# Demodulated linear layer and tanh recurrence, each added as a residual

A Trainium2 kernel in raw Bass, and a series of changes to it. Each change is traced through the code, then its result is given.

The kernel walks 512 tokens of 4 sequences in 16 blocks of 32 steps, with two 128-feature halves on the partitions. At each step the tensor engine multiplies a seven-step window of `h_t` by `wh_sb` into two of the four `z` banks (one per half, by even or odd step), of which only the newest four columns matter, and the scalar engine applies tanh back into `h_t`. The same step loop carries the next block's transpose of `x`, the product of the scaled `x` with `w0_sb` in `lin_ps` and that of `x2` with `wx_sb` in `input_ps`, while `stream_zeros` fills spare time with matmuls into `idle_ps`. The vector engine scales `x`, forms `x2`, seeds the `z` banks with input product plus bias, and adds the states into `sum_t`. Counting semaphores such as `z_seeded`, `z_ready`, `h_ready`, `lin_summed` and `x2_ready` order the engines, and the sync queue moves tokens in and results out.

## The reference

~~~python
import numpy as np
import jax
import jax.numpy as jnp
def _softmax(x, axis=-1):
    return jax.nn.softmax(x, axis=axis)
def _gelu(x):
    return jax.nn.gelu(x, approximate=True)
def _silu(x):
    return jax.nn.silu(x)
def _sigmoid(x):
    return jax.nn.sigmoid(x)
def _layernorm(x, axis=-1, eps=1e-05):
    m = jnp.mean(x, axis=axis, keepdims=True)
    v = jnp.var(x, axis=axis, keepdims=True)
    return (x - m) / jnp.sqrt(v + eps)
def _scatter_add(tgt, idx, src, axis=0):
    return tgt.at[idx].add(src)
def _segment_sum(src, seg, n):
    return jax.ops.segment_sum(src, seg, n)
kernel_name = 'mk_cond_resid_d2_seqx_r4_fd4b69'
def setup_inputs(seed: int=0):
    np.random.seed(seed)
    _w = jnp.asarray
    def _rec_inputs():
        import jax
        import jax.numpy as jnp
        _rk = jax.random.key(seed)
        x = -0.000125 + 0.9999 * jax.random.normal(jax.random.fold_in(_rk, 1), (4, 512, 256), jnp.float32)
        _lenS = 512 - jax.random.randint(jax.random.fold_in(_rk, 7), (4,), 0, max(1, 512 // 4) + 1, jnp.int32)
        _lenS2 = 512 - jax.random.randint(jax.random.fold_in(_rk, 8), (4,), 0, max(1, 512 // 4) + 1, jnp.int32)
        cond_1024 = 0.00513981 + 1.0024 * jax.random.normal(jax.random.fold_in(_rk, 11), (4, 256), jnp.float32)
        return (x, cond_1024)
    x, cond_1024 = _rec_inputs()
    def _L0_cond_setup():
        import jax, jax.numpy as jnp
        import numpy as np
        IN_FEATURES = 256
        OUT_FEATURES = 256
        BATCH = 32
        SEQ = 256
        EPS = 1e-08
        key = jax.random.key(seed)
        k1, k2, k3 = jax.random.split(key, 3)
        Efou = jax.random.normal(k1, (BATCH, SEQ, IN_FEATURES), dtype=jnp.float32)
        y = jax.random.normal(k2, (BATCH, IN_FEATURES), dtype=jnp.float32)
        weight = jax.random.normal(k3, (IN_FEATURES, OUT_FEATURES), dtype=jnp.float32)
        return {'Efou': Efou, 'y': y, 'weight': weight}
    _L0_cond_all = _L0_cond_setup()
    _L0_cond_in = {k: v for k, v in _L0_cond_all.items() if k in ('weight',)}
    del _L0_cond_all
    def _L1_cond_setup():
        import jax, jax.numpy as jnp
        import numpy as np
        N, T, D, H = (128, 128, 256, 256)
        key = jax.random.key(seed)
        k1, k2, k3, k4 = jax.random.split(key, 4)
        x = jax.random.normal(k1, (N, T, D), dtype=jnp.float32)
        h0 = jax.random.normal(k2, (N, H), dtype=jnp.float32)
        Wx = jax.random.normal(k3, (D, H), dtype=jnp.float32) / np.sqrt(D)
        Wh = jax.random.normal(k4, (H, H), dtype=jnp.float32) / np.sqrt(H)
        b = jnp.zeros((H,), dtype=jnp.float32)
        return {'x': x, 'h0': h0, 'Wx': Wx, 'Wh': Wh, 'b': b}
    _L1_cond_all = _L1_cond_setup()
    _L1_cond_in = {k: v for k, v in _L1_cond_all.items() if k in ('Wx', 'Wh', 'b')}
    del _L1_cond_all
    return {'x': x, 'cond_1024': cond_1024, 'L0_cond_weight': _L0_cond_in['weight'], 'L1_cond_Wx': _L1_cond_in['Wx'], 'L1_cond_Wh': _L1_cond_in['Wh'], 'L1_cond_b': _L1_cond_in['b']}
def reference(x, cond_1024, L0_cond_weight, L1_cond_Wx, L1_cond_Wh, L1_cond_b):
    import jax
    import jax.numpy as jnp
    def _L0_cond_ref(Efou, y, weight):
        import jax, jax.numpy as jnp
        import numpy as np
        IN_FEATURES = 256
        OUT_FEATURES = 256
        BATCH = 32
        SEQ = 256
        EPS = 1e-08
        scale = 1.0 / np.sqrt(np.float32(weight.shape[0]))
        ys = y * scale
        d = jax.lax.rsqrt(jnp.einsum('bi,io->bo', ys * ys, weight * weight) + EPS)
        out = jnp.einsum('bsi,io->bso', Efou * ys[:, None, :], weight) * d[:, None, :]
        return out
    def _L1_cond_ref(x, h0, Wx, Wh, b):
        import jax, jax.numpy as jnp
        import numpy as np
        N, T, D, H = (128, 128, 256, 256)
        xp = jnp.einsum('ntd,dh->nth', x, Wx) + b
        def step(prev_h, xp_t):
            next_h = jnp.tanh(xp_t + prev_h @ Wh)
            return (next_h, next_h)
        _, hs = jax.lax.scan(step, h0, jnp.swapaxes(xp, 0, 1))
        return jnp.swapaxes(hs, 0, 1)
    x = x + _L0_cond_ref(x, cond_1024, L0_cond_weight)
    x = x + _L1_cond_ref(x, cond_1024, L1_cond_Wx, L1_cond_Wh, L1_cond_b)
    return x
_drawn_inputs = setup_inputs
def setup_inputs(seed=0):
    import zlib
    import numpy as np
    out = dict(_drawn_inputs(seed))
    spreads = {'L1_cond_b': (0.0, 0.1)}
    factors = {}
    for name, (base, spread) in spreads.items():
        noise = np.random.default_rng([zlib.crc32(name.encode()), seed]).standard_normal(out[name].shape)
        drawn = base * np.exp(spread * noise) if base else spread * noise
        out[name] = jnp.asarray(drawn.astype(out[name].dtype))
    for name, factor in factors.items():
        out[name] = (out[name] * factor).astype(out[name].dtype)
    return out
~~~

## The kernel

This version passes the check below.

~~~python
from contextlib import ExitStack
import concourse.bass as bass
from concourse import mybir
F32 = mybir.dt.float32
BF16 = mybir.dt.bfloat16
ALU = mybir.AluOpType
ACT = mybir.ActivationFunctionType
P = 128
Q = 32
QUADS = P // Q
BANK = 512
EPS = 1e-8
DMA = 16
WINDOW = 7
FILL = {0: (704, 448, 192), 1: (384, 128)}
X_TRANSPOSE = 0
X_COPY = 1
LINEAR = 3
OUT_TRANSPOSE = 14
OUT_COPY, OUT_FREE = 15, 30
INPUT = 15
SEED_TAIL = (1, 2)
SEED_HEAD = (27, 28)
def build_cond_residual_rnn(nc, x, cond, w0, wx, wh, bias, out):
    B, T, D = x.shape
    HALVES = D // P
    L = P // B
    BLOCKS = T // L
    HL = L // 2
    PAD = (WINDOW - 1) * B
    SLOTS = L // 2
    assert HALVES == 2 and D == HALVES * P and T == BLOCKS * L and L % 4 == 0 and BLOCKS >= 4
    assert SEED_HEAD[0] // 2 + 1 - (WINDOW - 1) >= SLOTS // 2
    ctx = ExitStack()
    with ctx:
        def sb(name, shape, dtype=F32):
            return ctx.enter_context(nc.sbuf_tensor(name, shape, dtype))
        def bank(name):
            return ctx.enter_context(nc.psum_tensor(name, [P, BANK], F32))
        def sem(name):
            return ctx.enter_context(nc.semaphore(name))
        w0_sb = sb("w0_sb", [P, HALVES, D])
        wx_sb = sb("wx_sb", [P, HALVES, D])
        wh_sb = sb("wh_sb", [P, HALVES, D])
        w0_sq = sb("w0_sq", [P, HALVES, D])
        bias_rows = sb("bias_rows", [HALVES, P])
        bias_t = sb("bias_t", [P, HALVES])
        ident = sb("ident", [P, P])
        zeros = sb("zeros", [P, BANK], BF16)
        cond_rows = sb("cond_rows", [B, D])
        ys = sb("ys", [P, HALVES, B])
        ys_sq = sb("ys_sq", [P, HALVES, B])
        energy = sb("energy", [P, HALVES, B])
        minus_half = sb("minus_half", [P, HALVES, B])
        demod = sb("demod", [P, HALVES, B])
        tanh_probe = sb("tanh_probe", [1, 1])
        x_rows = sb("x_rows", [P, 2, D])
        x_t = sb("x_t", [P, HALVES, B, L])
        xs_t = sb("xs_t", [P, HALVES, B, L])
        lin_t = sb("lin_t", [P, HALVES, B, L])
        x2_next = sb("x2_next", [P, HALVES, B, L])
        x2_now = sb("x2_now", [P, HALVES, B, L])
        h_t = sb("h_t", [P, HALVES, PAD + L * B])
        sum_t = sb("sum_t", [P, HALVES, B, L])
        out_rows = sb("out_rows", [P, D])
        z = [[bank(f"z{half}_{parity}") for parity in ("even", "odd")] for half in range(HALVES)]
        rows_ps = bank("rows_ps")
        lin_ps = bank("lin_ps")
        input_ps = bank("input_ps")
        idle_ps = bank("idle_ps")
        xt_ps, out_ps = rows_ps[:, 0:D], rows_ps[:, D:2 * D]
        cond_ps = lin_ps[:, 0:HALVES * B]
        bias_ps = lin_ps[:, HALVES * B:HALVES * (B + 1)]
        energy_ps = input_ps[:, 0:HALVES * B]
        cond_loaded = sem("cond_loaded")
        w0_loaded = sem("w0_loaded")
        wx_loaded = sem("wx_loaded")
        wh_loaded = sem("wh_loaded")
        bias_loaded = sem("bias_loaded")
        x_first_loaded = sem("x_first_loaded")
        x_loaded = sem("x_loaded")
        zeros_set = sem("zeros_set")
        h_padded = sem("h_padded")
        ident_zeroed = sem("ident_zeroed")
        ident_ready = sem("ident_ready")
        minus_half_set = sem("minus_half_set")
        tanh_loaded = sem("tanh_loaded")
        cond_transposed = sem("cond_transposed")
        bias_ready = sem("bias_ready")
        ys_ready = sem("ys_ready")
        ys_sq_ready = sem("ys_sq_ready")
        w0_sq_ready = sem("w0_sq_ready")
        energy_summed = sem("energy_summed")
        energy_ready = sem("energy_ready")
        demod_ready = sem("demod_ready")
        z_opened = sem("z_opened")
        z_ready = [sem("z0_ready"), sem("z1_ready")]
        h_ready = [sem("h0_ready"), sem("h1_ready")]
        z_seeded = sem("z_seeded")
        x_transposed = sem("x_transposed")
        x_t_ready = sem("x_t_ready")
        xs_ready = sem("xs_ready")
        lin_summed = sem("lin_summed")
        lin_ready = sem("lin_ready")
        x2_ready = sem("x2_ready")
        x2_kept = sem("x2_kept")
        input_summed = sem("input_summed")
        sum_ready = sem("sum_ready")
        out_transposed = sem("out_transposed")
        out_rows_ready = sem("out_rows_ready")
        out_stored = sem("out_stored")
        def blocks(engine, block):
            block(0, True, False)
            with nc.Fori(1, BLOCKS - 1, engines=(engine.engine,), hint_back_edge=True) as i:
                block(i, False, False)
            block(BLOCKS - 1, False, True)
        def token_rows(dram, t0):
            return dram[:, bass.ds(t0, L), :]
        def split_rows(w):
            return w.rearrange("(k p) n -> p k n", p=P)
        block_ctx = ctx.enter_context(nc.Block())
        @block_ctx.sync
        def _(sp):
            sp.dma_start(cond_rows[:], cond).then_inc(cond_loaded, DMA)
            sp.dma_start(x_rows[:, 1, :], token_rows(x, 0)).then_inc(x_first_loaded, DMA)
            sp.dma_start(bias_rows[:], bias.rearrange("(h p) -> h p", p=P)).then_inc(bias_loaded, DMA)
            sp.dma_start(x_rows[:, 0, :], token_rows(x, L)).then_inc(x_loaded, DMA)
            def load(i):
                sp.wait_ge(x_transposed, i + 2)
                sp.dma_start(x_rows[:, 0, :], token_rows(x, (i + 2) * L)).then_inc(x_loaded, DMA)
            def store(i):
                sp.wait_ge(out_rows_ready, i + 1)
                sp.dma_start(token_rows(out, i * L), out_rows[:]).then_inc(out_stored, DMA)
            load(0)
            with sp.Fori(1, BLOCKS - 2) as i:
                load(i)
                store(i - 1)
            for i in range(BLOCKS - 3, BLOCKS):
                store(i)
            sp.wait_ge(out_stored, DMA * BLOCKS)
        @block_ctx.gpsimd
        def _(pool):
            nc.gpsimd.memset(ident[:], 0.0).then_inc(ident_zeroed, 1)
            nc.gpsimd.memset(minus_half[:], -0.5).then_inc(minus_half_set, 1)
            pool.wait_ge(ident_zeroed, 1)
            nc.gpsimd.affine_select(out=ident[:], in_=ident[:], compare_op=ALU.not_equal, fill=1.0,
                                    base=0, pattern=[[-1, P]], channel_multiplier=1).then_inc(ident_ready, 1)
            nc.gpsimd.memset(h_t[:, :, 0:PAD], 0.0).then_inc(h_padded, 1)
            nc.gpsimd.memset(h_t[:, :, (L - 1) * B:PAD + (L - 1) * B], 0.0).then_inc(h_padded, 1)
            pool.dma_start(wh_sb[:], split_rows(wh)).then_inc(wh_loaded, DMA)
            pool.wait_ge(minus_half_set, 1)
            pool.wait_ge(energy_ready, 1)
            nc.gpsimd.tensor_tensor(demod[:], energy[:], minus_half[:], ALU.pow).then_inc(demod_ready, 1)
        @block_ctx.tensor
        def _(pe):
            def stream_zeros(columns):
                while columns > 0:
                    n = min(columns, BANK)
                    nc.tensor.matmul(idle_ps[0:Q, 0:n], zeros[:, 0:Q], zeros[:, 0:n], start=True, stop=True,
                                     tile_position=(0, 0))
                    columns -= n
            def transpose_x(slot):
                for k in range(HALVES):
                    last = nc.tensor.transpose(xt_ps[:, k * P:(k + 1) * P], x_rows[:, slot, k * P:(k + 1) * P],
                                               ident[:])
                last.then_inc(x_transposed, 1)
            def transpose_out():
                for half in range(HALVES):
                    last = nc.tensor.transpose(out_ps[:, half * P:(half + 1) * P],
                                               sum_t[:, half].rearrange("p b t -> p (b t)"), ident[:])
                last.then_inc(out_transposed, 1)
            def by_tiles(dst, weights, half, moving, **flags):
                for q in range(QUADS):
                    at = half * P + Q * q
                    last = nc.tensor.matmul(dst[Q * q:Q * (q + 1), :], weights[:, at:at + Q], moving,
                                            tile_position=(0, Q * q), **flags)
                return last
            def product_pieces(dst, weights, tokens):
                pieces = [(half, b, k) for half in range(HALVES) for b in range(B) for k in range(HALVES)]
                def piece(n):
                    half, b, k = pieces[n]
                    at = half * P + b * L
                    return by_tiles(dst[:, at:at + L], weights[:, k], half, tokens[:, k, b],
                                    start=(k == 0), stop=(k == HALVES - 1))
                return [lambda n=n: piece(n) for n in range(len(pieces))]
            linear = product_pieces(lin_ps, w0_sb, xs_t)
            inputs = product_pieces(input_ps, wx_sb, x2_next)
            def spread(pieces, step):
                plan, at = {}, 0
                while at < len(pieces):
                    plan[step] = pieces[at:at + (2 if step % 2 == 0 else 1)]
                    at += len(plan[step])
                    step += 1
                return plan
            linear_at, inputs_at = spread(linear, LINEAR), spread(inputs, INPUT)
            assert max(linear_at) < OUT_TRANSPOSE < INPUT and max(inputs_at) < SEED_HEAD[0]
            pe.wait_ge(zeros_set, 1)
            for half in range(HALVES):
                for parity in range(2):
                    for q in range(QUADS):
                        last = nc.tensor.matmul(z[half][parity][Q * q:Q * (q + 1), 0:PAD + SLOTS * B], zeros[:, 0:Q],
                                                zeros[:, 0:PAD + SLOTS * B], start=True, stop=True,
                                                tile_position=(0, Q * q))
            last.then_inc(z_opened, 1)
            pe.wait_ge(ident_ready, 1)
            pe.wait_ge(cond_loaded, DMA)
            for k in range(HALVES):
                last = nc.tensor.transpose(cond_ps[:, k * B:(k + 1) * B], cond_rows[:, k * P:(k + 1) * P],
                                           ident[0:B, 0:B])
            last.then_inc(cond_transposed, 1)
            pe.wait_ge(x_first_loaded, DMA)
            transpose_x(1)
            stream_zeros(1536)
            pe.wait_ge(ys_sq_ready, 1)
            pe.wait_ge(w0_sq_ready, 1)
            for half in range(HALVES):
                for k in range(HALVES):
                    last = by_tiles(energy_ps[:, half * B:(half + 1) * B], w0_sq[:, k], half, ys_sq[:, k],
                                    start=(k == 0), stop=(k == HALVES - 1))
            last.then_inc(energy_summed, 1)
            pe.wait_ge(bias_loaded, DMA)
            nc.tensor.transpose(bias_ps, bias_rows[:], ident[0:HALVES, 0:HALVES]).then_inc(cond_transposed, 1)
            stream_zeros(1024)
            pe.wait_ge(bias_ready, 1)
            pe.wait_ge(xs_ready, 1)
            for piece in linear:
                last = piece()
            last.then_inc(lin_summed, 1)
            stream_zeros(3072)
            pe.wait_ge(wx_loaded, DMA)
            pe.wait_ge(x2_ready, 1)
            for piece in inputs:
                last = piece()
            last.then_inc(input_summed, 1)
            pe.wait_ge(wh_loaded, DMA)
            pe.wait_ge(h_padded, 2)
            stream_zeros(1024)
            pe.wait_ge(z_seeded, 2)
            ORDERS = ([(0, 0), (0, 1), (1, 0), (1, 1)], [(0, 0), (1, 0), (0, 1), (1, 1)])
            def block(i, first, last_block):
                for s in range(L):
                    if s in (SEED_TAIL[0] + 1, SEED_TAIL[1] + 1):
                        pe.wait_ge(z_seeded, 4 * i + 3 + SEED_TAIL.index(s - 1))
                    if not last_block and s in (SEED_HEAD[0] + 1, SEED_HEAD[1] + 1):
                        pe.wait_ge(z_seeded, 4 * i + 5 + SEED_HEAD.index(s - 1))
                    h_end = PAD + B * ((s - 1) % L + 1)
                    z_end = PAD + B * (s // 2 + 1)
                    waited = set()
                    for k, half in ORDERS[s % 2]:
                        if k not in waited:
                            pe.wait_ge(h_ready[k], i * L + s + 1)
                            waited.add(k)
                        last = by_tiles(z[half][s % 2][:, z_end - WINDOW * B:z_end], wh_sb[:, k], half,
                                        h_t[:, k, h_end - WINDOW * B:h_end], start=False, stop=True,
                                        skip_group_check=True)
                        if k == HALVES - 1:
                            last.then_inc(z_ready[half], 1)
                    if last_block and s == L - 1:
                        continue
                    pieces = 0
                    if not last_block:
                        if s == X_TRANSPOSE:
                            pe.wait_ge(x_loaded, DMA * (i + 1))
                            transpose_x(0)
                            pieces = 2
                        if s == LINEAR:
                            pe.wait_ge(xs_ready, i + 2)
                        if s == INPUT:
                            pe.wait_ge(x2_ready, i + 2)
                        for plan, done in ((linear_at, lin_summed), (inputs_at, input_summed)):
                            if s in plan:
                                for piece in plan[s]:
                                    last = piece()
                                if s == max(plan):
                                    last.then_inc(done, 1)
                                pieces = len(plan[s])
                    if not first and s == OUT_TRANSPOSE:
                        pe.wait_ge(sum_ready, 2 * i)
                        transpose_out()
                        pieces = 2
                    stream_zeros(FILL[s % 2][pieces])
            blocks(pe, block)
            pe.wait_ge(sum_ready, 2 * BLOCKS)
            transpose_out()
        @block_ctx.vector
        def _(dve):
            def cut(tile, lo, hi):
                return tile[:].rearrange("p h b t -> p (h b) t")[:, :, lo:hi]
            def per_column(tile):
                return tile[:].rearrange("p h (b o) -> p (h b) o", o=1).broadcast_to([P, HALVES * B, L])
            def scale_x(n):
                dve.wait_ge(x_t_ready, n)
                nc.vector.tensor_tensor(cut(xs_t, 0, L), cut(x_t, 0, L), per_column(ys), ALU.mult)\
                    .then_inc(xs_ready, 1)
            def make_x2(n):
                dve.wait_ge(lin_summed, n)
                product = lin_ps[:, 0:D].rearrange("p (c t) -> p c t", t=L)
                nc.vector.tensor_tensor(cut(lin_t, 0, L), product, per_column(demod), ALU.mult).then_inc(lin_ready, 1)
                dve.wait_ge(lin_ready, n)
                nc.vector.tensor_tensor(cut(x2_next, 0, L), cut(lin_t, 0, L), cut(x_t, 0, L), ALU.add)\
                    .then_inc(x2_ready, 1)
            def keep_x2(lo, hi):
                nc.vector.tensor_copy(cut(x2_now, lo, hi), cut(x2_next, lo, hi)).then_inc(x2_kept, 1)
            def add_out(lo, hi):
                for half in range(HALVES):
                    h = h_t[:, half, PAD + B * lo:PAD + B * hi].rearrange("p (t b) -> p b t", b=B)
                    last = nc.vector.tensor_tensor(sum_t[:, half, :, lo:hi], x2_now[:, half, :, lo:hi], h, ALU.add)
                last.then_inc(sum_ready, 1)
            def seed(parity, lo, hi):
                for half in range(HALVES):
                    src = input_ps[:, half * P:(half + 1) * P].rearrange("p (b u v) -> p v u b", b=B, v=2)
                    dst = z[half][parity][:, PAD + B * lo // 2:PAD + B * hi // 2].rearrange("p (u b) -> p u b", b=B)
                    last = nc.vector.tensor_scalar(dst, src[:, parity, lo // 2:hi // 2], bias_t[:, half:half + 1],
                                                   None, ALU.add)
                last.then_inc(z_seeded, 1)
            def states_written(count):
                for ready in h_ready:
                    dve.wait_ge(ready, count)
            nc.vector.memset(zeros[:], 0.0).then_inc(zeros_set, 1)
            dve.wait_ge(cond_transposed, 1)
            nc.vector.tensor_scalar(ys[:].rearrange("p h b -> p (h b)"), cond_ps, float(D) ** -0.5,
                                    None, ALU.mult).then_inc(ys_ready, 1)
            dve.wait_ge(ys_ready, 1)
            nc.vector.tensor_tensor(ys_sq[:], ys[:], ys[:], ALU.mult).then_inc(ys_sq_ready, 1)
            for half in range(HALVES):
                nc.vector.tensor_copy(h_t[:, half, PAD + B * (L - 1):PAD + B * L],
                                      cond_ps[:, half * B:(half + 1) * B]).then_inc(h_ready[half], 1)
            dve.wait_ge(w0_loaded, DMA)
            nc.vector.tensor_tensor(w0_sq[:], w0_sb[:], w0_sb[:], ALU.mult).then_inc(w0_sq_ready, 1)
            scale_x(1)
            dve.wait_ge(energy_summed, 1)
            nc.vector.tensor_scalar(energy[:].rearrange("p h b -> p (h b)"), energy_ps, EPS, None,
                                    ALU.add).then_inc(energy_ready, 1)
            dve.wait_ge(cond_transposed, 2)
            nc.vector.tensor_copy(bias_t[:], bias_ps).then_inc(bias_ready, 1)
            dve.wait_ge(demod_ready, 1)
            make_x2(1)
            dve.wait_ge(x2_ready, 1)
            keep_x2(0, HL)
            keep_x2(HL, L)
            dve.wait_ge(z_opened, 1)
            dve.wait_ge(input_summed, 1)
            dve.wait_ge(bias_ready, 1)
            for parity in range(2):
                seed(parity, 0, HL)
            def block(i, first, last_block):
                if not first:
                    states_written(i * L + 1)
                    dve.wait_ge(x2_kept, 2 * i + 1)
                    add_out(HL, L)
                for parity, s in enumerate(SEED_TAIL):
                    states_written(i * L + s + 1)
                    seed(parity, HL, L)
                if not first:
                    dve.wait_ge(sum_ready, 2 * i)
                    keep_x2(HL, L)
                if not last_block:
                    scale_x(i + 2)
                    dve.wait_ge(x2_kept, 2 * i + 2)
                    make_x2(i + 2)
                states_written(i * L + HL + 1)
                if not first:
                    dve.wait_ge(out_transposed, i)
                add_out(0, HL)
                if not last_block:
                    dve.wait_ge(x2_ready, i + 2)
                    dve.wait_ge(sum_ready, 2 * i + 1)
                    keep_x2(0, HL)
                    dve.wait_ge(input_summed, i + 2)
                    for parity, s in enumerate(SEED_HEAD):
                        states_written(i * L + s + 1)
                        seed(parity, 0, HL)
            blocks(dve, block)
            states_written(T + 1)
            dve.wait_ge(x2_kept, 2 * BLOCKS)
            add_out(HL, L)
        @block_ctx.scalar
        def _(act):
            act.dma_start(w0_sb[:], split_rows(w0)).then_inc(w0_loaded, DMA)
            act.dma_start(wx_sb[:], split_rows(wx)).then_inc(wx_loaded, DMA)
            act.wait_ge(minus_half_set, 1)
            nc.scalar.activation(tanh_probe[:], minus_half[0:1, 0, 0:1], ACT.Tanh).then_inc(tanh_loaded, 1)
            def copy_x(n):
                act.wait_ge(x_transposed, n)
                nc.scalar.copy(x_t[:].rearrange("p h b t -> p (h b t)"), xt_ps).then_inc(x_t_ready, 1)
            def copy_out(n):
                act.wait_ge(out_transposed, n)
                nc.scalar.copy(out_rows[:], out_ps).then_inc(out_rows_ready, 1)
            copy_x(1)
            def block(i, first, last_block):
                for s in range(L):
                    h_at, z_at = PAD + B * s, PAD + B * (s // 2)
                    for half in range(HALVES):
                        act.wait_ge(z_ready[half], i * L + s + 1)
                        nc.scalar.activation(h_t[:, half, h_at:h_at + B], z[half][s % 2][:, z_at:z_at + B],
                                             ACT.Tanh).then_inc(h_ready[half], 1)
                    if not last_block and s == X_COPY:
                        copy_x(i + 2)
                    if not first and s == OUT_COPY:
                        copy_out(i)
                    if not first and s == OUT_FREE:
                        act.wait_ge(out_stored, DMA * i)
            blocks(act, block)
            copy_out(BLOCKS)
_INS = ["x", "cond_1024", "L0_cond_weight", "L1_cond_Wx", "L1_cond_Wh", "L1_cond_b"]
_OUTS = [((4, 512, 256), "float32")]
def kernel(**inputs):
    import numpy as _np
    import concourse.bacc as _bacc
    from concourse import mybir as _mybir
    from concourse.bass_utils import run_bass_kernel_spmd as _run
    nc = _bacc.Bacc("TRN2", target_bir_lowering=False, num_devices=1)
    arrays, args = {}, []
    for name in _INS:
        a = _np.ascontiguousarray(inputs[name])
        arrays[f"in_{name}_dram"] = a
        args.append(nc.dram_tensor(f"in_{name}_dram", a.shape, _mybir.dt.from_np(a.dtype), kind="ExternalInput").ap())
    for i, (shape, dtype) in enumerate(_OUTS):
        dt = _mybir.dt.from_np(_np.dtype(dtype))
        args.append(nc.dram_tensor(f"out_{i}_dram", shape, dt, kind="ExternalOutput").ap())
    build_cond_residual_rnn(nc, *args)
    r = _run(nc, [arrays], core_ids=[0])
    return r.results[0]["out_0_dram"]
~~~

## The check

Each version is built for the chip and then run in the instruction-level simulator with its race detector on. The run must end, and the outputs must be finite and agree with the reference within bounds. A version can fail by a data race (a PSUM bank conflict among them), a semaphore race, a deadlock, NaN or inf, wrong values, a read of memory that it has not written, or a refusal by the build. The simulator fills memory that was never written with NaN and refuses most reads of bytes that still belong to an earlier tile.

## Change 1, to the kernel above

~~~diff
--- before.py
+++ after.py
@@ -146,7 +146,7 @@
             nc.gpsimd.affine_select(out=ident[:], in_=ident[:], compare_op=ALU.not_equal, fill=1.0,
                                     base=0, pattern=[[-1, P]], channel_multiplier=1).then_inc(ident_ready, 1)
             nc.gpsimd.memset(h_t[:, :, 0:PAD], 0.0).then_inc(h_padded, 1)
-            nc.gpsimd.memset(h_t[:, :, (L - 1) * B:PAD + (L - 1) * B], 0.0).then_inc(h_padded, 1)
+            nc.gpsimd.memset(h_t[:, :, L * B:PAD + (L - 1) * B], 0.0).then_inc(h_padded, 1)
             pool.dma_start(wh_sb[:], split_rows(wh)).then_inc(wh_loaded, DMA)
             pool.wait_ge(minus_half_set, 1)
             pool.wait_ge(energy_ready, 1)
~~~

The change starts the second `memset` of `h_t` at column `L * B` instead of `(L - 1) * B` and leaves its end where it was. Two things are to be checked: whether every column of `h_t` in the window read at step 0 of the first block is written before that read, and whether the `memset` stays clear of the initial state copied from `cond_ps`.

At step 0, `h_end = PAD + B * ((s - 1) % L + 1)` is 24 + 4 * 32 = 152, and the matmul reads `h_t[:, k, h_end - WINDOW * B:h_end]`, columns 124 to 151 of each half. Three writers precede it: the first `memset` covers 0 to 23, the changed one covers `L * B` = 128 to 147, and the `tensor_copy` from `cond_ps` covers 148 to 151. The activations write at column 24 + 4 * s, so 124 to 127 belong to s = 25 and are filled only after that step's matmuls. Columns 124 to 127 are unwritten at step 0.

The `memset` still ends at `PAD + (L - 1) * B` = 148, and the copy starts at 148, so the initial state is untouched.

The waits for `h_padded` at 2 and `h_ready[0]` at 1 pass, because they count instructions and not columns. The first window therefore reads memory of `h_t` that nothing has written. On a chip the junk would land in columns 0 to 3 of `z`, which no activation reads, so only the check's rule is broken.

Verdict: it reads memory that it has not written, or goes out of bounds.

Result: the version read memory that it had not written, or went out of bounds.

~~~text
RuntimeError: Attempt to read data for sbuf tensor h_t (id: 27) accessed memory that's partially uninitialized
~~~

## Change 2, to the kernel above

~~~diff
--- before.py
+++ after.py
@@ -12,13 +12,13 @@
 EPS = 1e-8
 DMA = 16
 WINDOW = 7
-FILL = {0: (704, 448, 192), 1: (384, 128)}
+FILL_EVEN, FILL_ODD, FILL_PIECE, FILL_TRANSPOSES = 640, 352, 32, 96
 X_TRANSPOSE = 0
 X_COPY = 1
-LINEAR = 3
+LINEAR = (4, 6, 8, 10)
 OUT_TRANSPOSE = 14
 OUT_COPY, OUT_FREE = 15, 30
-INPUT = 15
+INPUT = (16, 18, 20, 22)
 SEED_TAIL = (1, 2)
 SEED_HEAD = (27, 28)
 def build_cond_residual_rnn(nc, x, cond, w0, wx, wh, bias, out):
@@ -175,25 +175,14 @@
                     last = nc.tensor.matmul(dst[Q * q:Q * (q + 1), :], weights[:, at:at + Q], moving,
                                             tile_position=(0, Q * q), **flags)
                 return last
-            def product_pieces(dst, weights, tokens):
-                pieces = [(half, b, k) for half in range(HALVES) for b in range(B) for k in range(HALVES)]
-                def piece(n):
-                    half, b, k = pieces[n]
-                    at = half * P + b * L
-                    return by_tiles(dst[:, at:at + L], weights[:, k], half, tokens[:, k, b],
-                                    start=(k == 0), stop=(k == HALVES - 1))
-                return [lambda n=n: piece(n) for n in range(len(pieces))]
-            linear = product_pieces(lin_ps, w0_sb, xs_t)
-            inputs = product_pieces(input_ps, wx_sb, x2_next)
-            def spread(pieces, step):
-                plan, at = {}, 0
-                while at < len(pieces):
-                    plan[step] = pieces[at:at + (2 if step % 2 == 0 else 1)]
-                    at += len(plan[step])
-                    step += 1
-                return plan
-            linear_at, inputs_at = spread(linear, LINEAR), spread(inputs, INPUT)
-            assert max(linear_at) < OUT_TRANSPOSE < INPUT and max(inputs_at) < SEED_HEAD[0]
+            PIECES = [(half, k) for half in range(HALVES) for k in range(HALVES)]
+            def piece_of_product(dst, weights, tokens, half, k):
+                return by_tiles(dst[:, half * P:(half + 1) * P], weights[:, k], half,
+                                tokens[:, k].rearrange("p b t -> p (b t)"), start=(k == 0), stop=(k == HALVES - 1))
+            def whole_product(dst, weights, tokens):
+                for half, k in PIECES:
+                    last = piece_of_product(dst, weights, tokens, half, k)
+                return last
             pe.wait_ge(zeros_set, 1)
             for half in range(HALVES):
                 for parity in range(2):
@@ -202,15 +191,17 @@
                                                 zeros[:, 0:PAD + SLOTS * B], start=True, stop=True,
                                                 tile_position=(0, Q * q))
             last.then_inc(z_opened, 1)
+            stream_zeros(1280)
             pe.wait_ge(ident_ready, 1)
             pe.wait_ge(cond_loaded, DMA)
             for k in range(HALVES):
                 last = nc.tensor.transpose(cond_ps[:, k * B:(k + 1) * B], cond_rows[:, k * P:(k + 1) * P],
                                            ident[0:B, 0:B])
             last.then_inc(cond_transposed, 1)
+            stream_zeros(1408)
             pe.wait_ge(x_first_loaded, DMA)
             transpose_x(1)
-            stream_zeros(1536)
+            stream_zeros(640)
             pe.wait_ge(ys_sq_ready, 1)
             pe.wait_ge(w0_sq_ready, 1)
             for half in range(HALVES):
@@ -220,21 +211,17 @@
             last.then_inc(energy_summed, 1)
             pe.wait_ge(bias_loaded, DMA)
             nc.tensor.transpose(bias_ps, bias_rows[:], ident[0:HALVES, 0:HALVES]).then_inc(cond_transposed, 1)
-            stream_zeros(1024)
+            stream_zeros(512)
             pe.wait_ge(bias_ready, 1)
             pe.wait_ge(xs_ready, 1)
-            for piece in linear:
-                last = piece()
-            last.then_inc(lin_summed, 1)
-            stream_zeros(3072)
+            whole_product(lin_ps, w0_sb, xs_t).then_inc(lin_summed, 1)
+            stream_zeros(6144)
             pe.wait_ge(wx_loaded, DMA)
             pe.wait_ge(x2_ready, 1)
-            for piece in inputs:
-                last = piece()
-            last.then_inc(input_summed, 1)
+            whole_product(input_ps, wx_sb, x2_next).then_inc(input_summed, 1)
             pe.wait_ge(wh_loaded, DMA)
             pe.wait_ge(h_padded, 2)
-            stream_zeros(1024)
+            stream_zeros(1536)
             pe.wait_ge(z_seeded, 2)
             ORDERS = ([(0, 0), (0, 1), (1, 0), (1, 1)], [(0, 0), (1, 0), (0, 1), (1, 1)])
             def block(i, first, last_block):
@@ -257,28 +244,31 @@
                             last.then_inc(z_ready[half], 1)
                     if last_block and s == L - 1:
                         continue
-                    pieces = 0
+                    fill = FILL_EVEN if s % 2 == 0 else FILL_ODD
                     if not last_block:
                         if s == X_TRANSPOSE:
                             pe.wait_ge(x_loaded, DMA * (i + 1))
                             transpose_x(0)
-                            pieces = 2
-                        if s == LINEAR:
+                            fill = FILL_TRANSPOSES
+                        if s == LINEAR[0]:
                             pe.wait_ge(xs_ready, i + 2)
-                        if s == INPUT:
+                        if s == INPUT[0]:
                             pe.wait_ge(x2_ready, i + 2)
-                        for plan, done in ((linear_at, lin_summed), (inputs_at, input_summed)):
-                            if s in plan:
-                                for piece in plan[s]:
-                                    last = piece()
-                                if s == max(plan):
-                                    last.then_inc(done, 1)
-                                pieces = len(plan[s])
+                        if s in LINEAR:
+                            last = piece_of_product(lin_ps, w0_sb, xs_t, *PIECES[LINEAR.index(s)])
+                            fill = FILL_PIECE
+                        if s in INPUT:
+                            last = piece_of_product(input_ps, wx_sb, x2_next, *PIECES[INPUT.index(s)])
+                            fill = FILL_PIECE
+                        if s == LINEAR[-1]:
+                            last.then_inc(lin_summed, 1)
+                        if s == INPUT[-1]:
+                            last.then_inc(input_summed, 1)
                     if not first and s == OUT_TRANSPOSE:
                         pe.wait_ge(sum_ready, 2 * i)
                         transpose_out()
-                        pieces = 2
-                    stream_zeros(FILL[s % 2][pieces])
+                        fill = FILL_TRANSPOSES
+                    stream_zeros(fill)
             blocks(pe, block)
             pe.wait_ge(sum_ready, 2 * BLOCKS)
             transpose_out()
~~~

The change replaces the per-batch pieces of both products with four pieces per product at the steps listed in `LINEAR` and `INPUT`, and resizes the zero streams. Two things are to be checked: whether each accumulation in `lin_ps` and `input_ps` keeps its partial sums across the `start` flags of its bank, and whether `lin_summed` and `input_summed` rise once per block, on the last piece.

Both products issue (half, k) in the order (0,0), (0,1), (1,0), (1,1) with `start=(k == 0)`, at steps 4, 6, 8, 10 for `lin_ps` and 16, 18, 20, 22 for `input_ps`. The Trainium skill's page "PSUM — Partial Sum Buffer" states that a starting matmul clears the written bits, not the data, over its bank in the quadrants it writes. When (1,0) clears them, half 0 is already complete in columns 0 to 127. Between (half,0) and (half,1) the tensor engine writes only `z` banks and `idle_ps`, since the transposes into `rows_ps` fall at steps 0 and 14. The partial sums survive.

`lin_summed` rises at step 10 and `input_summed` at step 22, each on the `last` just returned by piece (1,1) and only when `not last_block`. One in the prologue and one in each of blocks 0 to 14 make 16, matching the waits up to 16.

Refilling is ordered too. `xs_ready` at i + 2 follows `make_x2(i + 1)` on the in-order vector queue, and `x2_ready` at i + 2 follows the seeds that read `input_ps`.

Verdict: it passes the check.

Result: the version passed the check.

## Change 3, on top of change 2

This one passes the check and is taken as given; a later change starts from it.

~~~diff
--- before.py
+++ after.py
@@ -12,7 +12,7 @@
 EPS = 1e-8
 DMA = 16
 WINDOW = 7
-FILL_EVEN, FILL_ODD, FILL_PIECE, FILL_TRANSPOSES = 640, 352, 32, 96
+FILL_EVEN, FILL_ODD, FILL_PIECE, FILL_TRANSPOSES = 640,352,32,96
 X_TRANSPOSE = 0
 X_COPY = 1
 LINEAR = (4, 6, 8, 10)
@@ -109,6 +109,7 @@
         out_transposed = sem("out_transposed")
         out_rows_ready = sem("out_rows_ready")
         out_stored = sem("out_stored")
+        assert X_TRANSPOSE < LINEAR[0] and LINEAR[-1] < OUT_TRANSPOSE < INPUT[0] and INPUT[-1] < SEED_HEAD[0]
         def blocks(engine, block):
             block(0, True, False)
             with nc.Fori(1, BLOCKS - 1, engines=(engine.engine,), hint_back_edge=True) as i:
~~~

## Change 4, on top of change 3

~~~diff
--- before.py
+++ after.py
@@ -43,7 +43,6 @@
         wx_sb = sb("wx_sb", [P, HALVES, D])
         wh_sb = sb("wh_sb", [P, HALVES, D])
         w0_sq = sb("w0_sq", [P, HALVES, D])
-        bias_rows = sb("bias_rows", [HALVES, P])
         bias_t = sb("bias_t", [P, HALVES])
         ident = sb("ident", [P, P])
         zeros = sb("zeros", [P, BANK], BF16)
@@ -70,7 +69,6 @@
         idle_ps = bank("idle_ps")
         xt_ps, out_ps = rows_ps[:, 0:D], rows_ps[:, D:2 * D]
         cond_ps = lin_ps[:, 0:HALVES * B]
-        bias_ps = lin_ps[:, HALVES * B:HALVES * (B + 1)]
         energy_ps = input_ps[:, 0:HALVES * B]
         cond_loaded = sem("cond_loaded")
         w0_loaded = sem("w0_loaded")
@@ -86,7 +84,6 @@
         minus_half_set = sem("minus_half_set")
         tanh_loaded = sem("tanh_loaded")
         cond_transposed = sem("cond_transposed")
-        bias_ready = sem("bias_ready")
         ys_ready = sem("ys_ready")
         ys_sq_ready = sem("ys_sq_ready")
         w0_sq_ready = sem("w0_sq_ready")
@@ -124,7 +121,7 @@
         def _(sp):
             sp.dma_start(cond_rows[:], cond).then_inc(cond_loaded, DMA)
             sp.dma_start(x_rows[:, 1, :], token_rows(x, 0)).then_inc(x_first_loaded, DMA)
-            sp.dma_start(bias_rows[:], bias.rearrange("(h p) -> h p", p=P)).then_inc(bias_loaded, DMA)
+            sp.dma_start(bias_t[:], bias.rearrange("(h p) -> p h", p=P)).then_inc(bias_loaded, DMA)
             sp.dma_start(x_rows[:, 0, :], token_rows(x, L)).then_inc(x_loaded, DMA)
             def load(i):
                 sp.wait_ge(x_transposed, i + 2)
@@ -181,8 +178,11 @@
                 return by_tiles(dst[:, half * P:(half + 1) * P], weights[:, k], half,
                                 tokens[:, k].rearrange("p b t -> p (b t)"), start=(k == 0), stop=(k == HALVES - 1))
             def whole_product(dst, weights, tokens):
-                for half, k in PIECES:
-                    last = piece_of_product(dst, weights, tokens, half, k)
+                for half in range(HALVES):
+                    for k in range(HALVES):
+                        last = nc.tensor.matmul(dst[:, half * P:(half + 1) * P], weights[:, k, half * P:(half + 1) * P],
+                                                tokens[:, k].rearrange("p b t -> p (b t)"),
+                                                start=(k == 0), stop=(k == HALVES - 1))
                 return last
             pe.wait_ge(zeros_set, 1)
             for half in range(HALVES):
@@ -202,31 +202,29 @@
             stream_zeros(1408)
             pe.wait_ge(x_first_loaded, DMA)
             transpose_x(1)
-            stream_zeros(640)
+            stream_zeros(0)
             pe.wait_ge(ys_sq_ready, 1)
             pe.wait_ge(w0_sq_ready, 1)
             for half in range(HALVES):
                 for k in range(HALVES):
-                    last = by_tiles(energy_ps[:, half * B:(half + 1) * B], w0_sq[:, k], half, ys_sq[:, k],
-                                    start=(k == 0), stop=(k == HALVES - 1))
+                    last = nc.tensor.matmul(energy_ps[:, half * B:(half + 1) * B], w0_sq[:, k, half * P:(half + 1) * P],
+                                            ys_sq[:, k], start=(k == 0), stop=(k == HALVES - 1))
             last.then_inc(energy_summed, 1)
-            pe.wait_ge(bias_loaded, DMA)
-            nc.tensor.transpose(bias_ps, bias_rows[:], ident[0:HALVES, 0:HALVES]).then_inc(cond_transposed, 1)
             stream_zeros(512)
-            pe.wait_ge(bias_ready, 1)
             pe.wait_ge(xs_ready, 1)
             whole_product(lin_ps, w0_sb, xs_t).then_inc(lin_summed, 1)
-            stream_zeros(6144)
+            stream_zeros(1024)
             pe.wait_ge(wx_loaded, DMA)
             pe.wait_ge(x2_ready, 1)
             whole_product(input_ps, wx_sb, x2_next).then_inc(input_summed, 1)
             pe.wait_ge(wh_loaded, DMA)
             pe.wait_ge(h_padded, 2)
-            stream_zeros(1536)
-            pe.wait_ge(z_seeded, 2)
+            stream_zeros(1024)
             ORDERS = ([(0, 0), (0, 1), (1, 0), (1, 1)], [(0, 0), (1, 0), (0, 1), (1, 1)])
             def block(i, first, last_block):
                 for s in range(L):
+                    if first and s < 2:
+                        pe.wait_ge(z_seeded, s + 1)
                     if s in (SEED_TAIL[0] + 1, SEED_TAIL[1] + 1):
                         pe.wait_ge(z_seeded, 4 * i + 3 + SEED_TAIL.index(s - 1))
                     if not last_block and s in (SEED_HEAD[0] + 1, SEED_HEAD[1] + 1):
@@ -322,8 +320,6 @@
             dve.wait_ge(energy_summed, 1)
             nc.vector.tensor_scalar(energy[:].rearrange("p h b -> p (h b)"), energy_ps, EPS, None,
                                     ALU.add).then_inc(energy_ready, 1)
-            dve.wait_ge(cond_transposed, 2)
-            nc.vector.tensor_copy(bias_t[:], bias_ps).then_inc(bias_ready, 1)
             dve.wait_ge(demod_ready, 1)
             make_x2(1)
             dve.wait_ge(x2_ready, 1)
@@ -331,7 +327,7 @@
             keep_x2(HL, L)
             dve.wait_ge(z_opened, 1)
             dve.wait_ge(input_summed, 1)
-            dve.wait_ge(bias_ready, 1)
+            dve.wait_ge(bias_loaded, DMA)
             for parity in range(2):
                 seed(parity, 0, HL)
             def block(i, first, last_block):
~~~

The change loads the bias directly into `bias_t`, removes its transpose path, uses full-width matmuls in the prologue, shortens zero streams and moves the `z_seeded` wait into the first two steps. Two things are to be checked: whether the DMA fills `bias_t` in the layout `seed` reads, before it reads, and whether each of those steps waits for the seeds of the banks it accumulates into.

`seed` reads `bias_t[:, half:half + 1]`, so partition p must hold element half * 128 + p. `bias.rearrange("(h p) -> p h", p=P)` names exactly that element at position [p, h], and `dve.wait_ge(bias_loaded, DMA)` holds the seeds until all 16 increments have arrived. Layout and order would serve. The source pattern itself is another matter: 128 elements of step 1 outside, and a last dimension of 2 elements whose step is 128. The last dimension is not contiguous, and the transfer falls apart into 256 runs of one 4-byte element.

For the seeds, `seed(0, 0, HL)` writes both even banks and raises `z_seeded` to 1, and `seed(1, 0, HL)` writes both odd banks and raises it to 2. Step 0 accumulates into `z[half][0]` after waiting for 1, and step 1 into `z[half][1]` after waiting for 2. Each step is covered for its own banks.

The waits and the full-width matmuls are never run. The sync queue's `sp.dma_start(bias_t[:], bias.rearrange("(h p) -> p h", p=P))` has to be built first, and in this raw Bass kernel the build refuses a DMA with such a last dimension unless it is explicitly allowed.

Verdict: the build refuses it.

Result: the version was refused by the build.

~~~text
ValueError: Your last dimension for in_L1_cond_b_dram ap.ap=[[1, 128], [128, 2]] isn't contiguous! This results in O(n) DMAs for 1 element each. Fix or silence with `dma_start(..., allow_slow_non_contiguous=True)` or `with nc.allow_non_contiguous_dma(reason=...)`, which add [1, 1] padding
  line 408, in kernel: build_cond_residual_rnn(nc, *args)
  line 120, in build_cond_residual_rnn: @block_ctx.sync
  line 124, in _: sp.dma_start(bias_t[:], bias.rearrange("(h p) -> p h", p=P)).then_inc(bias_loaded, DMA)
~~~

## Change 5, on top of change 2

~~~diff
--- before.py
+++ after.py
@@ -109,6 +109,7 @@
         out_transposed = sem("out_transposed")
         out_rows_ready = sem("out_rows_ready")
         out_stored = sem("out_stored")
+        assert X_TRANSPOSE < LINEAR[0] and LINEAR[-1] < OUT_TRANSPOSE < INPUT[0] and INPUT[-1] < SEED_HEAD[0]
         def blocks(engine, block):
             block(0, True, False)
             with nc.Fori(1, BLOCKS - 1, engines=(engine.engine,), hint_back_edge=True) as i:
@@ -198,10 +199,9 @@
                 last = nc.tensor.transpose(cond_ps[:, k * B:(k + 1) * B], cond_rows[:, k * P:(k + 1) * P],
                                            ident[0:B, 0:B])
             last.then_inc(cond_transposed, 1)
-            stream_zeros(1408)
             pe.wait_ge(x_first_loaded, DMA)
             transpose_x(1)
-            stream_zeros(640)
+            stream_zeros(1536)
             pe.wait_ge(ys_sq_ready, 1)
             pe.wait_ge(w0_sq_ready, 1)
             for half in range(HALVES):
~~~

The change removes `stream_zeros(1408)` before the wait for `x_first_loaded`, lengthens the stream after `transpose_x(1)` to 1536 columns, and adds an assertion on the scheduled steps. Two things are to be checked: whether `transpose_x(1)` and the energy matmuls are ordered behind their inputs by semaphores and not by stream length, and whether the assertion is true of the printed constants.

`transpose_x(1)` reads `x_rows[:, 1, :]` and `ident`. The single DMA into that slot adds 16 to `x_first_loaded`, and `pe.wait_ge(x_first_loaded, DMA)` stands directly before the transpose; `pe.wait_ge(ident_ready, 1)` stands earlier on the same queue. Its output `xt_ps` in `rows_ps` has no earlier user. The energy matmuls read `ys_sq` and `w0_sq` behind `pe.wait_ge(ys_sq_ready, 1)` and `pe.wait_ge(w0_sq_ready, 1)`, both raised by the vector instructions that write those tensors. They write `energy_ps` in `input_ps`, which nothing has used before. The removed stream ordered none of this.

The lengthened `stream_zeros(1536)` is three matmuls of 512 columns from `zeros`, filled before `zeros_set`, into `idle_ps`, which no engine reads. It raises no semaphore, so no count changes.

The assertion evaluates 0 < 4, 10 < 14 < 16 and 22 < 27 with the constants of the version it starts from. Every comparison is true, and construction continues with the same waits and increments around the two streams.

Verdict: it passes the check.

Result: the version passed the check.

## Change 6, on top of change 2

~~~diff
--- before.py
+++ after.py
@@ -109,6 +109,7 @@
         out_transposed = sem("out_transposed")
         out_rows_ready = sem("out_rows_ready")
         out_stored = sem("out_stored")
+        assert X_TRANSPOSE < LINEAR[0] and LINEAR[-1] < OUT_TRANSPOSE < INPUT[0] and INPUT[-1] < SEED_HEAD[0]
         def blocks(engine, block):
             block(0, True, False)
             with nc.Fori(1, BLOCKS - 1, engines=(engine.engine,), hint_back_edge=True) as i:
@@ -221,8 +222,7 @@
             whole_product(input_ps, wx_sb, x2_next).then_inc(input_summed, 1)
             pe.wait_ge(wh_loaded, DMA)
             pe.wait_ge(h_padded, 2)
-            stream_zeros(1536)
-            pe.wait_ge(z_seeded, 2)
+            stream_zeros(1024)
             ORDERS = ([(0, 0), (0, 1), (1, 0), (1, 1)], [(0, 0), (1, 0), (0, 1), (1, 1)])
             def block(i, first, last_block):
                 for s in range(L):
~~~

The change removes the tensor engine's wait for `z_seeded` to reach 2 before the first block, shortens the preceding zero stream to 1024 columns, and adds an assertion on the scheduled steps. Two things are to be checked: whether the assertion is true of the printed constants, and whether the first `seed` writes into `z` are ordered before the matmuls of steps 0 and 1.

With `LINEAR = (4, 6, 8, 10)` and `INPUT = (16, 18, 20, 22)`, the assertion checks 0 < 4, 10 < 14 < 16 and 22 < 27, which is true.

The first `seed(0, 0, HL)` writes `z[0][0]` on all 128 partitions, columns 24 to 55, once `z_opened`, `input_summed` and `bias_ready` are each 1. The last tensor work it waits for is the prologue's input product. After raising `input_summed`, the tensor engine waits for `wh_loaded`, `h_padded` at 2 and, at step 0, `h_ready[0]` and `h_ready[1]` at 1. Those last counts were raised by the early `tensor_copy` of each half from `cond_ps`, long before any seed. `stream_zeros(1024)` takes time but orders nothing. The first remaining wait on `z_seeded` stands at step 2, for 3.

So step 0's matmul into `z[0][0]`, columns 0 to 27, and the seed of the same bank are unordered, and even overlap in columns 24 to 27. The Trainium skill's page "PSUM — Partial Sum Buffer" forbids two engines in one bank and quadrant at once. A late seed would also overwrite the recurrent product.

Verdict: it fails with a data race.

Result: the version failed with a data race.

~~~text
PsumBankConflict: PSUM bank conflict (core 0): DVE WRITE(z0_even) and the earlier PE WRITE(z0_even) both use PSUM bank 0, partitions 0-31, and nothing orders them: the earlier instruction is PE instruction #101 and engine DVE is only synchronized with PE instructions through #90. Two engines may not access one 2048-byte PSUM bank within the same 32-partition quadrant at the same time, reads included and whether or not their bytes overlap (here partitions 0-31 on PE and 0-127 on DVE): the bank is one single-ported RAM per partition and the hardware does not arbitrate. On trn2 the NEFF runs to completion and NRT reports TRAINIUM_NC_ERROR_TYPE_PSUM_COLLISION (NRT_EXEC_COMPLETED_WITH_ERR, code 1004), a colliding read can return corrupted data and a colliding Activation or DVE write is mostly dropped; measured for every pairing of a PE write, an Activation read or write and a DVE read or write in one block, clean across quadrants and across banks. Order the two with a semaphore wait, or put them on different banks. (neuron-cc's scheduler fences such pairs, in a pass concourse does not run; Tile serializes the accesses to each PSUM bank.)
[cut]
~~~
